# A change to a kernel

A Trainium2 kernel in raw Bass. Each change is traced through the code before it is run; then its result is given, and at the end why.

## The inputs

From the reference program:

~~~python
kernel_name = 'mk_vit_tower_d2_tok_img256_r4_d0c51f'
~~~

The reference program's inputs, by name, type and shape:

~~~text
x: float32 [64, 64, 64, 3]
L0_tok_fc0_w: float32 [3, 64]
L0_tok_fc0_b: float32 [64]
L0_tok_w1r: float32 [4, 64, 64, 16, 16]
L0_tok_w1i: float32 [4, 64, 64, 16, 16]
L0_tok_w2r: float32 [4, 64, 64, 16, 16]
L0_tok_w2i: float32 [4, 64, 64, 16, 16]
L0_tok_pw_w: float32 [4, 64, 64]
L0_tok_pw_b: float32 [4, 64]
L0_tok_gamma: float32 [4, 64]
L0_tok_beta: float32 [4, 64]
L0_tok_fc1_w: float32 [64, 128]
L0_tok_fc1_b: float32 [128]
L0_tok_fc2_w: float32 [128, 1]
L0_tok_fc2_b: float32 [1]
L0_attn_t: float32 [4]
L0_attn_w_qkv: float32 [64, 384]
L0_attn_mem_kv: float32 [2, 4, 32, 4]
L0_attn_w_out: float32 [128, 64]
L0_attn_b_out: float32 [64]
L0_attn_g_out: float32 [64]
L0_attn_g_pre: float32 [64]
L0_ffn_Wg: float32 [8, 64]
L0_ffn_bg: float32 [8]
L0_ffn_W1: float32 [8, 256, 64]
L0_ffn_b1: float32 [8, 256]
L0_ffn_W2: float32 [8, 64, 256]
L0_ffn_b2: float32 [8, 64]
L1_attn_Wq: float32 [64, 64]
L1_attn_bq: float32 [64]
L1_attn_Wk: float32 [64, 64]
L1_attn_bk: float32 [64]
L1_attn_Wv: float32 [64, 64]
L1_attn_bv: float32 [64]
L1_attn_Wo: float32 [64, 64]
L1_attn_bo: float32 [64]
L1_ffn_gate_w: float32 [64, 16]
L1_ffn_gate_b: float32 [16]
L1_ffn_w1: float32 [16, 64, 128]
L1_ffn_b1: float32 [16, 128]
L1_ffn_w2: float32 [16, 128, 64]
L1_ffn_b2: float32 [16, 64]
L1_ffn_gamma: float32 [64]
L1_ffn_beta: float32 [64]
~~~

## The kernel

This version passes the check below. Parts that the changes do not touch are left out, as marked.

~~~python
from contextlib import ExitStack
import numpy as np
import concourse.bass as bass
from concourse import mybir
F32 = mybir.dt.float32
F16 = mybir.dt.float16
ACT = mybir.ActivationFunctionType
ALU = mybir.AluOpType
AX = mybir.AxisListType
P = 128
C = 64
S = 64
PX = S * S
M1, M2 = 16, 16
K1 = 2 * M1
L = 4
CH = 4
NCH = K1 // CH
MC = CH * M2
Q = 4
GI = 2 * Q
BK = 512
EPS = 1e-5
ENGINES = 5
NU = 2 * NCH
ACC = P + 4 * NU + 1
def dft_constants():
# ... lines 28 to 41 left out
    part = np.stack([np.stack([cs, sn], 1), np.stack([sn, -cs], 1)], 0)
# ... lines 43 to 45 left out
    hc, hs = np.cos(h_ang).reshape(2, 32, K1), np.sin(h_ang).reshape(2, 32, K1)
# ... lines 47 to 51 left out
    dc = np.zeros((1, 4 * 2 * K1))
    dc[0, 0] = dc[0, K1] = 1
# ... lines 54 to 65 left out
def tower_layout(x, fc0_w, fc0_b, w1r, w1i, w2r, w2i, pw_w):
    x, fc0_w, fc0_b, pw_w, w1r, w1i, w2r, w2i = (
        np.asarray(t) for t in (x, fc0_w, fc0_b, pw_w, w1r, w1i, w2r, w2i))
    B = x.shape[0]
# ... lines 70 to 89 left out
def build(nc, d, B, out):
    NP, NG = B // 2, B // GI
    MB = 16
    NB = B // MB
    with ExitStack() as ctx:
        def sem(name):
# ... lines 96 to 102 stand in the diff
        ident = sb("ident", [P, P])
        fwq = sb("fwq", [P, 4 * M2])
        ghq = sb("ghq", [P, 8 * K1])
# ... lines 106 to 121 stand in the diff
        bn = sb("bn", [P, 32])
        acc = sb("acc", [P, ACC])
        acc_w = sb("acc_w", [P, ACC])
# ... lines 125 to 132 stand in the diff
        fc1 = sb("fc1", [P, P])
# ... lines 134 to 140 stand in the diff
            assert off + n <= ARENA, (off, shape)
            v = arena[0:parts, off:off + n]
            if len(shape) == 2:
                v = v.rearrange("p (a b) -> p a b", a=shape[0])
            if len(shape) == 3:
                v = v.rearrange("p (a b c) -> p a b c", a=shape[0], b=shape[1])
            if len(shape) == 4:
                v = v.rearrange("p (a b c e) -> p a b c e", a=shape[0], b=shape[1], c=shape[2])
            return v
        banks = ctx.enter_context(nc.psum_tensor("bank", [P, 8, BK], F32))
        bank = [banks[:, i, :] for i in range(8)]
        phase_done = sem("phase_done")
        zeroed = sem("zeroed")
        waited = {e.engine: sem(f"waited_{n}") for n, e in (
            ("sync", nc.sync), ("tensor", nc.tensor), ("scalar", nc.scalar), ("vector", nc.vector), ("gpsimd", nc.gpsimd))}
# ... lines 156 to 168 left out
        fc0_done, fc0_first, fc0_second = sem("fc0_done"), sem("fc0_first"), sem("fc0_second")
        spec0_stored = [sem("spec0_stored_first"), sem("spec0_stored_others")]
        pw0_copied = sem("pw0_copied")
        gram_done, gram_step = sem("gram_done"), sem("gram_step")
        even_loaded, even_step, even_stored = sem("even_loaded"), sem("even_step"), sem("even_stored")
        S0 = 2 * MC * C
# ... lines 175 to 177 left out
        S0 += 768 * NQ + 2048
        v0 = at(S0, B, K1)
        S0 += B * K1
        f0m = at(S0, 4, P)
# ... lines 182 to 189 stand in the diff
        def sync_spectrum0(sp):
            sp.dma_start(g0, d["c_g0"]).then_inc(x0_loaded[0], 16)
            for j, (a, b) in enumerate(X0_LOADS):
# ... lines 193 to 205 stand in the diff
                pe.wait_ge(x0_loaded[x0_load_of[i]], X0_COUNT[x0_load_of[i]])
                if i > 0:
# ... lines 208 to 214 left out
            def cols0(i):
# ... lines 216 to 218 left out
                for k in range(4):
                    part, wh = k // 2, k % 2
# ... lines 221 to 248 left out
                if (i, 1) in ROUND_AT:
                    channels0(ROUND_AT[i, 1])
# ... lines 251 to 272 stand in the diff
            def cols_out(i):
                dve.wait_ge(cols0_done, i + 1)
                dve.tensor_copy(v0[:, 8 * i:8 * i + 8, :].rearrange("p b k -> p (b k)"), bank[2 + i % 2][:, 0:256]).then_inc(cols0_copied, 1)
            def rows_out(i):
# ... lines 277 to 279 left out
                dve.tensor_copy(z0[i % 2][0:96], banks[0:96, 0:2, :].rearrange("p a (b x) -> p (a b) x", b=2)
                                ).then_inc(rows0_copied, 1)
            def channels_out(r):
                dve.wait_ge(fc0_done, 2 * r + 1)
# ... lines 284 to 291 stand in the diff
                if (i, 0) in ROUND_AT:
                    channels_out(ROUND_AT[i, 0])
# ... lines 294 to 299 left out
            dve.wait_ge(gram_done, 1)
            for u in range(2):
                half_p = slice(u * C, (u + 1) * C)
                dve.tensor_copy(wx[half_p, :], bank[0][half_p, u * C:(u + 1) * C]).then_inc(pw0_copied, 1)
# ... lines 304 to 318 stand in the diff
        N_CONST = 16 * (5 + 2 + 12 + 3 + 3)
        def scalar_spectrum0(act):
            act.dma_start(f0c, d["c_f0"]).then_inc(cols_loaded, 16)
            for u in range(2):
                act.dma_start(z0[u][96:97], d["c_dc"].rearrange("a (q x) -> a q x", q=1).to_broadcast([1, 4, 256])
# ... lines 324 to 330 stand in the diff
            for u in range(2):
                act.dma_start(fb2[u * C:(u + 1) * C, :], d["c_fb2"]).then_inc(const_loaded, 16)
            act.wait_ge(zeroed, 2)
            for u in range(2):
                half_p = slice(u * C, (u + 1) * C)
                act.dma_start(fc0b[half_p, :], d["fc0_b"].rearrange("(c a) -> c a", a=1)).then_inc(const_loaded, 16)
                act.dma_start(fc0t[half_p, C * u:C * u + 3], d["fc0_t"]).then_inc(const_loaded, 16)
                act.dma_start(pw[half_p, u * C:(u + 1) * C], d["pw_t"][0]).then_inc(const_loaded, 16)
                act.dma_start(wst[half_p, :], d["pw_t"][0]).then_inc(const_loaded, 16)
# ... lines 340 to 344 left out
            for r in range(4 * NB):
                act.wait_ge(fc0_done, 2 * r + 2)
# ... lines 347 to 357 stand in the diff
                cols = slice(k * EV * C, (k + 1) * EV * C)
                if n > 0:
                    pool.wait_ge(even_stored, 16 * n)
                pool.dma_start(ev_w, d["w_modes"][l, 0, :, k * EV:(k + 1) * EV].rearrange("p m o -> p (m o)")).then_inc(even_loaded, 16)
                pool.dma_start(ev_t, d["w_turned"][l, :, k * EV:(k + 1) * EV].rearrange("p m o -> p (m o)")).then_inc(even_loaded, 16)
                a = C if k * EV == M1 else 0
                pool.wait_ge(even_loaded, 32 * n + 32)
                pool.tensor_scalar(ev_w[:, a:], ev_w[:, a:], 0.5, None, ALU.mult).then_inc(even_step, 1)
                pool.tensor_scalar(ev_t, ev_t, sign[:], None, ALU.mult).then_inc(even_step, 1)
                pool.wait_ge(even_step, 3 * n + 2)
                pool.tensor_tensor(ev_w[:, a:], ev_w[:, a:], ev_t[:, a:], ALU.add).then_inc(even_step, 1)
                pool.wait_ge(even_step, 3 * n + 3)
                pool.dma_start(w_even[l, :, cols], ev_w).then_inc(even_stored, 16)
# ... lines 371 to 378 stand in the diff
            pool.memset(ones[:], 1.0).then_inc(zeroed, 1)
            pool.wait_ge(zeroed, 6)
            pool.memset(sign[0:C, :], 0.5).then_inc(zeroed, 1)
            pool.wait_ge(zeroed, 7)
            pool.memset(sign[C:P, :], -0.5).then_inc(zeroed, 1)
            pool.wait_ge(zeroed, 8)
# ... lines 385 to 394 left out
        prod_done, prod_copied, crossed, s_squared = sem("prod_done"), sem("prod_copied"), sem("crossed"), sem("s_squared")
        mix_open, mix_done, mixed_turned = sem("mix_open"), sem("mix_done"), sem("mixed_turned")
        mixed_stored = [sem("mixed_stored_even"), sem("mixed_stored_odd")]
        bn_step, bn_sum, bn_root = sem("bn_step"), sem("bn_sum"), sem("bn_root")
        HB = C // 2
        W_AT = 0
        S_AT = W_AT + 3 * MC * C
        R_AT = S_AT + 3 * B * MC
# ... lines 403 to 420 stand in the diff
            return l * (S_USES[c % 3] * 16) + (c // 3 * 16 + 16)
        def load_weights(sp, l, c):
            sp.dma_start(w_sb[c % 3], d["w_modes"][l, c]).then_inc(w_loaded[c % 3], 16)
        def load_modes(sp, l, c):
            sp.dma_start(w_sb[0][:, K1:], d["w_modes"][l, c, :, K1:]).then_inc(w_loaded[0], 16)
        def load_even(sp, l):
            sp.dma_start(w_sb[0][:, 0:K1].rearrange("p m o -> p (m o)"), w_even[l]).then_inc(w_loaded[0], 16)
        def sync_mix(sp, l, first, final=False):
# ... lines 429 to 436 left out
            def store(c):
                sp.wait_ge(mixed_turned, (l * NCH + c) * 4 + 4)
                sp.sem_inc(waited[sp.engine], 1)
                for t in range(4):
                    row = t % 2 * C + t // 2 * HB
# ... lines 442 to 471 left out
        def tensor_mix(pe, l):
            def product(n):
                c, v = n // 2, n % 2
                if v == 0:
                    pe.wait_ge(real_down, l * NCH + c + 1)
                    pe.wait_ge(imag_up, l * NCH + c + 1)
# ... lines 478 to 481 left out
                if n > 1:
                    pe.wait_ge(mixed_turned, (l * NU + n - 1) * 2)
                    pe.sem_inc(waited[pe.engine], 1)
                z = both(c)
# ... lines 486 to 521 stand in the diff
                                    mm.then_inc(mix_open, 1)
                mm.then_inc(mix_done, 1)
            product(0)
            for n in range(NU):
# ... lines 526 to 528 left out
            pe.wait_ge(bn_step, l * BN_STEPS + 4)
            pe.sem_inc(waited[pe.engine], 1)
            pe.matmul(bank[0][:, 0:2], half[:], bn[:, 8:10], start=True, stop=True).then_inc(bn_sum, 1)
        def scalar_mix(act, l, first):
            def rotate(c):
                act.wait_ge(s_loaded[c % 3], s_count(l, c))
                act.sem_inc(waited[act.engine], 1)
# ... lines 536 to 562 stand in the diff
            act.sem_inc(waited[act.engine], 1)
            act.activation(bn[:, 14:15], bn[:, 13:14], ACT.Sqrt).then_inc(bn_root, 1)
        BN_STEPS = 12
        def vector_mix(dve, l, first):
            def rotate(c):
                dve.wait_ge(s_loaded[c % 3], s_count(l, c))
                dve.sem_inc(waited[dve.engine], 1)
# ... lines 570 to 605 stand in the diff
            base = l * BN_STEPS
            dve.wait_ge(layer_loaded, l * 96 + 96)
            dve.wait_ge(crossed, (l * NU + NU) * 2)
            dve.sem_inc(waited[dve.engine], 1)
            dve.tensor_tensor(acc_p[:], acc[:], acc_w[:], ALU.mult).then_inc(bn_step, 1)
            dve.scalar_tensor_tensor(out=bn[:, 9:10], in0=dc[:, 1:2], scalar=0.5, in1=dc[:, 0:1], op0=ALU.mult, op1=ALU.add).then_inc(bn_step, 1)
            dve.wait_ge(bn_step, base + 2)
            dve.tensor_reduce(bn[:, 8:9], acc_p[:], AX.X, ALU.add).then_inc(bn_step, 1)
# ... lines 614 to 630 left out
        NS = 4
# ... lines 632 to 636 left out
        next_done, evicted, squared = sem("next_done"), sem("evicted"), sem("squared")
        px_turned = sem("px_turned")
        wdft_done, wdft_turned, hdft_done, hdft_turned = (
            sem("wdft_done"), sem("wdft_turned"), sem("hdft_done"), sem("hdft_turned"))
        spec_stored = sem("spec_stored")
        grp = [at(u * PX, M2, GI, HB) for u in range(2)]
        a2 = [at(2 * PX + u * PX // 2, C, 2, M1) for u in range(2)]
        F_AT = 3 * PX
        pb = [at(F_AT + k * PX, 2, PX // 2) for k in (2, 0, 3, 1)]
        F_AT += NS * PX
        hT = [at(F_AT + u * PX, 2, HB, 2, 32) for u in range(2)]
        F_AT += 2 * PX
# ... lines 649 to 657 stand in the diff
        QUAD = [slice(32 * i, 32 * i + 32) for i in range(4)]
        chunk = lambda p, T: pb[p % NS][:, :, T * BK:(T + 1) * BK]
        slot = lambda s: banks[:, 2 * s:2 * s + 2, :]
        def load_group(sp, l, g, cs):
            if g > 1:
                sp.wait_ge(rows_done, (l * NP + (g - 1) * Q) * 2)
# ... lines 664 to 699 left out
        def turn_rows(dve, l, p, hc, s):
# ... lines 701 to 703 left out
            dve.transpose(a2[p % 2].rearrange("p (v c) a m -> p v (c a m)", v=2)[:, :, hc * 512:(hc + 1) * 512],
                          slot(s)).then_inc(rows_turned, 1)
        def add_p(dve, l, p, T, s):
            if T == 0:
                dve.wait_ge(p_loaded[p % NS], l * (USES * 16) + (USES * 16 + p // NS * 16 + 16))
                dve.sem_inc(waited[dve.engine], 1)
# ... lines 710 to 716 stand in the diff
                sp.sem_inc(spec_stored, 16)
            def store(p):
                sp.wait_ge(evicted, (l * NP + p) * 4 + 4)
                sp.sem_inc(waited[sp.engine], 1)
                for i in range(2):
                    sp.dma_start(y_dram[p].rearrange("(v c) (i x) -> i c v x", v=2, i=2)[i], pb[p % NS][CHAN[i]]).then_inc(p_stored[p % NS], 16)
# ... lines 723 to 728 stand in the diff
                else:
                    load_pair(sp, l, p)
# ... lines 731 to 738 stand in the diff
                    load_piece(sp, l, n)
                if n > 1 and (n - 2) % Q == Q - 1:
                    store_spectra((n - 2) // Q)
                if n == NP - 2:
                    load_modes(sp, l + 1, 0)
                    if first:
                        sp.wait_ge(even_stored, 16 * N_EVEN * L)
# ... lines 746 to 760 left out
            sp.wait_ge(spec_stored, l * (NG * 16) + (NG * 16 + 16))
            sp.sem_inc(waited[sp.engine], 1)
        def tensor_fuse(pe, l, first):
# ... lines 764 to 770 stand in the diff
                n = l * NP + p
                if T == 0:
                    pe.wait_ge(rows_turned, n * 2 + 2)
                    if p > 0:
# ... lines 775 to 786 stand in the diff
                    for i in range(2):
                        for v in range(2):
                            mm = pe.matmul(bank[2 * Y_SLOT[T] + i][CHAN[v], :], wx[CHAN[i], :], pb[p % NS][CHAN[i], v, T * BK:(T + 1) * BK],
                                           start=False, stop=True, tile_position=(i * C, v * C))
                mm.then_inc(y_done, 1)
            def next_of(p, T):
                n = l * NP + p
                if p == 0 and T == 0:
                    pe.wait_ge(pw_loaded, l * 32 + 32)
                    pe.sem_inc(waited[pe.engine], 1)
                pe.wait_ge(h_made, n * 4 + T + 1)
# ... lines 798 to 807 stand in the diff
                        mm = pe.matmul(bank[2 * NEXT_SLOT[T] + v][CHAN[i], :], wst[CHAN[v], :], pb[p % NS][CHAN[v], i, T * BK:(T + 1) * BK],
                                       start=True, stop=True, tile_position=(v * C, i * C))
                mm.then_inc(next_done, 1)
            def w_dft(p, i):
# ... lines 812 to 819 stand in the diff
                        for c in range(4):
                            mm = pe.matmul(bank[4 + g][QUAD[c], 0:256], fwq[QUAD[g], s * 32:(s + 1) * 32],
                                           hT[p % 2][QUAD[g], i, :, s, c * CQ:(c + 1) * CQ],
                                           start=(s == 0), stop=(s == 1), tile_position=(32 * g, 32 * c))
                mm.then_inc(wdft_done, 1)
# ... lines 825 to 832 stand in the diff
                    for j in range(4):
                        ro, v = j // 2, j % 2
                        col = (k * 2 + ro) * K1
                        for c in range(4):
                            mm = pe.matmul(bank[4 + c][QUAD[j], 256:512], ghq[QUAD[c], col:col + K1],
                                           t1[p % 2][QUAD[c], hh * 2 + v, :, :, ri * M2:(ri + 1) * M2],
                                           start=(k == 0), stop=(k == 3), tile_position=(32 * c, 32 * j))
# ... lines 840 to 871 stand in the diff
                if first:
                    act.wait_ge(y_done, n * 4 + T + 1)
                    act.activation(chunk(p, T), slot(Y_SLOT[T]), ACT.Gelu, bias=shift[:], scale=scale[:]).then_inc(h_made, 1)
                else:
                    act.wait_ge(y_added, n * 4 + T + 1)
                    act.activation(chunk(p, T), chunk(p, T), ACT.Gelu, bias=shift[:], scale=scale[:]).then_inc(h_made, 1)
            def evict(p, T):
                n = l * NP + p
                act.wait_ge(px_turned, n * 4 + T + 1)
# ... lines 881 to 903 stand in the diff
            def add(p, T):
                if not first:
                    add_p(dve, l, p, T, Y_SLOT[T])
            def px_turn(p, T):
                n = l * NP + p
                dve.wait_ge(h_made, n * 4 + T + 1)
                if T == 0 and p > 1:
                    dve.wait_ge(wdft_done, n * 2 - 2)
                dve.transpose(hT[p % 2].rearrange("p i h s c -> p i (h s c)")[:, :, T * BK:(T + 1) * BK], chunk(p, T)).then_inc(px_turned, 1)
            def w_turn(p, i):
# ... lines 914 to 917 left out
                dve.transpose(t1[p % 2][:, :, i].rearrange("p g c k -> p g (c k)"),
                              banks[:, 4:8, 0:256].rearrange("p g (h c) -> p g c h", c=CQ)).then_inc(wdft_turned, 1)
            def h_turn(p):
                g, q = p // Q, p % Q
                dve.wait_ge(hdft_done, l * NP + p + 1)
# ... lines 923 to 929 stand in the diff
            for n in range(NP + 2):
                now, before, after = n < NP, 0 < n <= NP, n + 1 < NP
# ... lines 932 to 960 stand in the diff
            gpsimd_negate(pool, l + 1)
            if first:
# ... lines 963 to 965 left out
                pool.wait_ge(even_stored, 16 * N_EVEN * L)
# ... lines 967 to 992 left out
        def tensor_last(pe):
# ... lines 994 to 1002 left out
            def y_of(p, T):
                if T == 0:
                    pe.wait_ge(rows_turned, R + p * 2 + 2)
                    if p > 0:
                        pe.wait_ge(y_added, A + p * 4)
                if T == 1:
                    pe.wait_ge(y_added, A + p * 4 + 1)
                if T > 1:
                    if p < NP - 1:
                        pe.wait_ge(rows_turned, R + p * 2 + 1 + T)
                    else:
                        pe.wait_ge(y_added, A + p * 4 + T)
                spectral(pe, p, T, 0, True).then_inc(y_done, 1)
            def first(k, i):
# ... lines 1017 to 1026 left out
            def second(k):
# ... lines 1028 to 1032 left out
                for j in range(4):
                    i, v = j // 2, j % 2
                    mm = pe.matmul(bank[6 + g % 2][32 * j:32 * j + 32, :], win[:, 31 - w:63 - w],
                                   gb[(2 * k + i) % NB_G][:, v * BK:(v + 1) * BK], start=(w == 0), stop=(w == 15),
                                   tile_position=(0, 32 * j))
# ... lines 1038 to 1041 left out
            for n in range(NP + 1):
                now, before, after = n < NP, n > 0, n + 1 < NP
# ... lines 1044 to 1071 left out
        def scalar_last(act):
            A = (L - 1) * NP * 4
            def gelu(p, T):
                act.wait_ge(y_added, A + p * 4 + T + 1)
                act.activation(chunk(p, T), chunk(p, T), ACT.Gelu, bias=shift[:], scale=scale[:]).then_inc(h_made, 1)
# ... lines 1077 to 1175 left out
        def sync_load_weights(sp):
            load = lambda dst, src: sp.dma_start(dst, src).then_inc(tail_loaded, 16)
            row = lambda name: d[name].rearrange("(a c) -> a c", a=1)
# ... lines 1179 to 1211 left out
        def vector_norm(dve, k, src, dst, after=None):
# ... lines 1213 to 1228 left out
            def scale(h):
# ... lines 1230 to 1247 left out
        RMS, NRMS = steps("square", "sumsq", "root", "floor", "inverse", "scale")
# ... lines 1249 to 1511 left out
        comb_dram = [nc.dram_tensor(f"comb{m}", [(E0, E1)[m], TG * BK], F32, kind="Internal").ap() for m in range(2)]
# ... lines 1513 to 1539 left out
        def sync_comb(sp, m):
# ... lines 1541 to 1545 left out
            def load(g):
# ... lines 1547 to 1549 left out
                for h in range(2):
                    part = slice(h * pairs // 2, (h + 1) * pairs // 2)
# ... lines 1552 to 1563 left out
        def vector_ones(dve, keep):
            def after(h):
# ... lines 1566 to 1636 left out
        def tensor_experts(pe, m):
# ... lines 1638 to 1649 left out
            def second(i):
# ... lines 1651 to 1654 left out
                for a in range(2):
                    mm = pe.matmul(bank[6 + G % 2][a * C:(a + 1) * C, :], w2[m][:, (i % ST // H * 2 + a) * H + i % H, :],
                                   hid[n % 4][:, a * BK:(a + 1) * BK], start=(i % ST == 0), stop=(a == 1 and i % ST == ST - 1),
                                   tile_position=(0, a * C))
                mm.then_inc(ex_used, 1)
            def bias(G):
                pe.matmul(bank[6 + G % 2][0:C, :], b2[m], combT[0:E, G, :], start=False, stop=True,
                          tile_position=(0, 0)).then_inc(y_sum, 1)
# ... lines 1663 to 1747 left out
        def tensor_self(pe):
            def project(g):
                u = g % 2
                for j in range(2):
                    pe.matmul(lane_bank[u][1][PAR[j], :], selfw[C:P, j * C:(j + 1) * C], xT2[C:P, g, :], start=True, stop=True,
                              tile_position=(C, j * C))
# ... lines 1754 to 2085 left out
    B = x.shape[0]
# ... lines 2087 to 2090 left out
~~~

## The check

Each version is built for the chip and then run in the instruction-level simulator with its race detector on. The run must end, and the outputs must be finite and agree with the reference within bounds. A version can fail by a data race, a semaphore race, a deadlock, NaN or inf, wrong values, a read of memory that it has not written, or a refusal by the build. The simulator fills memory that was never written with NaN and refuses most reads of bytes that still belong to an earlier tile.

## Change 1, to the kernel above

~~~diff
--- before.py
+++ after.py
@@ -96,7 +96,7 @@
             return ctx.enter_context(nc.semaphore(name))
         def sb(name, shape):
             return ctx.enter_context(nc.sbuf_tensor(name, shape, F32))
-        spec_in = nc.dram_tensor("spec_in", [NCH, P, B, MC], F32, kind="Internal").ap()
+        spec_in = nc.dram_tensor("spec_in", [NCH, P, NG, MC * GI], F32, kind="Internal").ap()
         spec_out = nc.dram_tensor("spec_out", [NCH, P, NG, 2, GI * C // 2], F32, kind="Internal").ap()
         y_dram = nc.dram_tensor("y_dram", [NP, P, PX], F32, kind="Internal").ap()
         w_even = nc.dram_tensor("w_even", [L, P, K1 * C], F32, kind="Internal").ap()
@@ -106,16 +106,13 @@
         ga = sb("ga", [P, 2 * S])
         fb2 = sb("fb2", [P, 2 * S])
         half = sb("half", [P, P])
-        pw = sb("pw", [P, P])
         wx = sb("wx", [P, C])
-        wxd = sb("wxd", [3, P])
         wst = sb("wst", [P, C])
         wneg = sb("wneg", [P, C])
         pwb = sb("pwb", [P, 1])
         pwx = sb("pwx", [P, 1])
         gamma = sb("gamma", [P, 1])
         beta = sb("beta", [P, 1])
-        fc0t = sb("fc0t", [P, P])
         fc0b = sb("fc0b", [P, 1])
         scale = sb("scale", [P, 1])
         shift = sb("shift", [P, 1])
@@ -125,8 +122,6 @@
         acc_p = sb("acc_p", [P, ACC])
         dc = sb("dc", [P, 2])
         sel = sb("sel", [96, 3])
-        same = sb("same", [96, 96])
-        gram = sb("gram", [96, 96])
         gram_x = sb("gram_x", [96, 3])
         ones = sb("ones", [P, 1])
         sign = sb("sign", [P, 1])
@@ -134,7 +129,7 @@
         fc1b = sb("fc1b", [P, 1])
         fc2 = sb("fc2", [P, 1])
         fc2b = sb("fc2b", [P, 1])
-        ARENA = 46208
+        ARENA = 47232
         arena = sb("arena", [P, ARENA])
         def at(off, *shape, parts=P):
             n = int(np.prod(shape))
@@ -182,8 +177,13 @@
         f0c = at(S0 + 512, 4, P, parts=97)
         g0 = at(S0 + 1024, P)
         S0 += 1024 + P
-        spec0 = [at(S0 + t * NCH * MB * MC, NCH, MB, 2, K1) for t in range(3)]
-        assert S0 + 3 * NCH * MB * MC <= ARENA - 1152
+        spec0 = [at(S0 + t * NCH * MB * MC, NCH, MB * MC) for t in range(3)]
+        by_image = lambda t, k: spec0[t % 3][:, k].rearrange("p (g r k b) -> p r g b k", g=MB // GI, r=2, k=K1)
+        S0 += 3 * NCH * MB * MC
+        fc0t, pw, wxd = at(S0, P), at(S0 + P, P), at(S0 + 2 * P, P, parts=3)
+        same, gram = at(S0 + 3 * P, 96, parts=96), at(S0 + 3 * P + 96, 96, parts=96)
+        EV_AT = ARENA - 2176
+        assert S0 + 3 * P + 192 <= EV_AT
         ROUND_AT = {(i, h): (i - 3) * 2 + h for i in range(3, NQ + 1) for h in range(2)}
         LAST = len(ROUND_AT)
         fc0_set = lambda r: 4 if r <= LAST or r % 2 == 0 else 0
@@ -193,13 +193,13 @@
                 sp.dma_start(x0_all[:, 4 * a:4 * b], d["x_rows"][4 * a:4 * b].rearrange("q p x -> p q x")).then_inc(x0_loaded[j], 16)
             load_modes(sp, 0, 0)
             load_weights(sp, 0, 1)
-            sp.wait_ge(even_stored, 64)
-            load_even(sp, 0)
             for t in range(NB):
                 sp.wait_ge(fc0_first, 4 * t + 4)
                 sp.wait_ge(fc0_second, 4 * t + 4)
-                sp.dma_start(spec_in[:, :, t * MB:(t + 1) * MB, :].rearrange("h p b m -> p h (b m)"),
-                             spec0[t % 3].rearrange("p h b m k -> p h (b m k)")).then_inc(spec0_stored[min(t, 1)], 16)
+                gs = slice(t * MB // GI, (t + 1) * MB // GI)
+                sp.dma_start(spec_in[:, :, gs].rearrange("h p g x -> p h (g x)"), spec0[t % 3]).then_inc(spec0_stored[min(t, 1)], 16)
+            sp.wait_ge(even_stored, 64)
+            load_even(sp, 0)
             sp.wait_ge(spec0_stored[1], 16 * (NB - 1))
         def tensor_spectrum0(pe):
             def rows0(i):
@@ -251,22 +251,23 @@
             for r in range(LAST, 4 * NB):
                 channels0(r)
             pe.wait_ge(const_loaded, N_CONST)
+            pe.wait_ge(zeroed, 8)
             pe.wait_ge(fc0_first, 4 * NB)
             pe.wait_ge(fc0_second, 4 * NB)
-            pe.matmul(bank[0][:, 0:P], fc0t[:], pw[:], start=True, stop=True)
-            pe.matmul(bank[1][:, 0:1], pw[:], fc0b[:], start=True, stop=True).then_inc(gram_done, 1)
+            pe.matmul(bank[0][:, 0:P], fc0t, pw, start=True, stop=True)
+            pe.matmul(bank[1][:, 0:1], pw, fc0b[:], start=True, stop=True).then_inc(gram_done, 1)
             for i in range(4 * NQ):
                 for wh in range(2):
                     x = x0_all[:, i, wh * 96:(wh + 1) * 96]
                     mm = pe.matmul(bank[2][0:96, 0:96], x, x, start=(i == 0 and wh == 0), stop=(i == 4 * NQ - 1 and wh == 1))
             mm.then_inc(gram_done, 1)
             pe.wait_ge(gram_step, 1)
-            pe.matmul(bank[4][0:96, 0:3], gram[:], sel[:], start=True, stop=True).then_inc(gram_done, 1)
+            pe.matmul(bank[4][0:96, 0:3], gram, sel[:], start=True, stop=True).then_inc(gram_done, 1)
             pe.wait_ge(gram_step, 2)
             pe.matmul(bank[5][0:3, 0:3], gram_x[:], sel[:], start=True, stop=True).then_inc(gram_done, 1)
             pe.wait_ge(gram_step, 3)
             pe.wait_ge(pw0_copied, 5)
-            pe.matmul(bank[6][0:3, 0:P], gram_x[0:3], wxd[:], start=True, stop=True).then_inc(gram_done, 1)
+            pe.matmul(bank[6][0:3, 0:P], gram_x[0:3], wxd, start=True, stop=True).then_inc(gram_done, 1)
             pe.wait_ge(gram_step, 4)
             pe.matmul(bank[7][:, 0:1], acc_p[0:3, 0:P], ones[0:3], start=True, stop=True).then_inc(gram_done, 1)
         def vector_spectrum0(dve):
@@ -284,8 +285,9 @@
                 if r == 12:
                     dve.wait_ge(spec0_stored[0], 16)
                 k, b = r % 4 * 2, fc0_set(r)
-                dve.tensor_copy(spec0[r // 4 % 3][:, k].rearrange("p b r k -> p r b k"),
-                                banks[:, b:b + 2, :].rearrange("p r (b k) -> p r b k", b=MB)).then_inc(fc0_first, 1)
+                for h in range(2):
+                    i = dve.tensor_copy(by_image(r // 4, k)[:, h], banks[:, b + h, :].rearrange("p (g b k) -> p g b k", g=MB // GI, b=GI))
+                i.then_inc(fc0_first, 1)
             for i in range(NQ + 1):
                 if i < NQ:
                     rows_out(i)
@@ -304,15 +306,16 @@
                 dve.tensor_copy(wxd[:, u * C:(u + 1) * C], bank[0][0:3, 0:C]).then_inc(pw0_copied, 1)
             dve.tensor_copy(pwx[:], bank[1][:, 0:1]).then_inc(pw0_copied, 1)
             dve.wait_ge(const_loaded, N_CONST)
+            dve.wait_ge(zeroed, 8)
             dve.wait_ge(gram_done, 2)
-            dve.tensor_tensor(gram[:], bank[2][0:96, 0:96], same[:], ALU.mult).then_inc(gram_step, 1)
+            dve.tensor_tensor(gram, bank[2][0:96, 0:96], same, ALU.mult).then_inc(gram_step, 1)
             dve.wait_ge(gram_done, 3)
             dve.tensor_copy(gram_x[:], bank[4][0:96, 0:3]).then_inc(gram_step, 1)
             dve.wait_ge(gram_done, 4)
             dve.tensor_copy(gram_x[0:3], bank[5][0:3, 0:3]).then_inc(gram_step, 1)
             dve.wait_ge(gram_done, 5)
             dve.wait_ge(pw0_copied, 5)
-            dve.tensor_tensor(acc_p[0:3, 0:P], bank[6][0:3, 0:P], wxd[:], ALU.mult).then_inc(gram_step, 1)
+            dve.tensor_tensor(acc_p[0:3, 0:P], bank[6][0:3, 0:P], wxd, ALU.mult).then_inc(gram_step, 1)
             dve.wait_ge(gram_done, 6)
             dve.tensor_scalar(acc[:, 0:1], bank[7][:, 0:1], 0.5, None, ALU.mult).then_inc(gram_step, 1)
             dve.wait_ge(gram_step, 5)
@@ -324,7 +327,7 @@
                               ).then_inc(cols_loaded, 16)
             act.dma_start(f0m, d["fc0_modes"]).then_inc(cols_loaded, 16)
             loads = [(ident[:], "c_ident"), (fwq[:], "c_fw_q"), (ghq[:], "c_gh_q"), (ga[:], "c_ga"), (half[:], "c_half"),
-                     (sel[:], "c_sel"), (same[:], "c_same")]
+                     (sel[:], "c_sel"), (same, "c_same")]
             for dst, name in loads:
                 act.dma_start(dst, d[name]).then_inc(const_loaded, 16)
             act.dma_start(acc_w[:], d["c_acc"].to_broadcast([P, ACC])).then_inc(const_loaded, 16)
@@ -347,11 +350,12 @@
                 if r == 12:
                     act.wait_ge(spec0_stored[0], 16)
                 k, b = r % 4 * 2 + 1, fc0_set(r) + 2
-                act.activation(spec0[r // 4 % 3][:, k].rearrange("p b r k -> p r b k"),
-                               banks[:, b:b + 2, :].rearrange("p r (b k) -> p r b k", b=MB), ACT.Copy).then_inc(fc0_second, 1)
+                for h in range(2):
+                    i = act.activation(by_image(r // 4, k)[:, h], banks[:, b + h, :].rearrange("p (g b k) -> p g b k", g=MB // GI, b=GI), ACT.Copy)
+                i.then_inc(fc0_second, 1)
         EV = 8
         N_EVEN = K1 // EV
-        ev_w, ev_t = at(ARENA - 1152, EV * C), at(ARENA - 1152 + EV * C, EV * C)
+        ev_w, ev_t = at(EV_AT, EV * C), at(EV_AT + EV * C, EV * C)
         def gpsimd_even(pool, l):
             for k in range(N_EVEN):
                 n = l * N_EVEN + k
@@ -371,8 +375,8 @@
         def gpsimd_negate(pool, n):
             pool.tensor_scalar(wneg[C:P, :], wst[C:P, :], -1.0, None, ALU.mult).then_inc(negated, 1)
         def gpsimd_spectrum0(pool):
-            pool.memset(fc0t[:], 0.0).then_inc(zeroed, 1)
-            pool.memset(pw[:], 0.0).then_inc(zeroed, 1)
+            pool.memset(fc0t, 0.0).then_inc(zeroed, 1)
+            pool.memset(pw, 0.0).then_inc(zeroed, 1)
             pool.memset(bn[:], 0.0).then_inc(zeroed, 1)
             pool.memset(acc[:], 0.0).then_inc(zeroed, 1)
             pool.memset(dc[:], 0.0).then_inc(zeroed, 1)
@@ -403,18 +407,19 @@
         M_AT = R_AT + 2 * B * MC
         X_AT = M_AT + 4 * B * HB
         w_sb = [at(W_AT + u * MC * C, MC, C) for u in range(3)]
-        s_sb = [at(S_AT + u * B * MC, B, MC) for u in range(3)]
-        r_sb = [at(R_AT + u * B * MC, B, MC) for u in range(2)]
+        s_sb = [at(S_AT + u * B * MC, NG, MC * GI) for u in range(3)]
+        r_sb = [at(R_AT + u * B * MC, NG, MC * GI) for u in range(2)]
         m_sb = [at(M_AT + 2 * u * B * HB, NG, 2, GI * HB) for u in range(2)]
         x2 = [at(X_AT + 4 * BK * v, 4 * BK) for v in range(2)]
         junk = at(X_AT + 8 * BK, 2 * BK)
         junk_dc = at(X_AT + 10 * BK, 2 * B)
         ROW = (slice(0, C), slice(C, P))
+        quarter = lambda v, h: banks[:, 4 * v + 2 * h:4 * v + 2 * h + 2, :].rearrange("p q x -> p (q x)")
         W_USES = [len(range(u, NCH, 3)) + (u == 0) for u in range(3)]
         S_USES = [len(range(u, NCH, 3)) for u in range(3)]
         def both(c):
             s_at, r_at = S_AT + c % 3 * B * MC, R_AT + c % 2 * B * MC
-            return at(s_at, 2, r_at - s_at)[:, :, 0:B * MC].rearrange("p r (b m) -> p r b m", b=B)
+            return at(s_at, 2, r_at - s_at)[:, :, 0:B * MC].rearrange("p r (g m b) -> p r g m b", g=NG, m=MC)
         def w_count(l, c):
             return l * (W_USES[c % 3] * 16) + (c // 3 * 16 + 16 + (16 if c % 3 == 0 else 0))
         def s_count(l, c):
@@ -486,36 +491,33 @@
                 for q in range(4):
                     for h in range(2):
                         m0 = v * K1 + h * M1 + 4 * q
-                        if q % 2 == 0:
-                            mm = pe.matmul(bank[4 * v + q][ROW[h], :], wst[ROW[0], :],
-                                           z[ROW[0], :, :, m0:m0 + 4].rearrange("p r b m -> p m r b"),
-                                           start=True, stop=True, tile_position=(0, h * C))
-                        else:
-                            o = bank[4 * v + q][ROW[h], :].rearrange("p (k r b) -> p k r b", k=4, r=2)
-                            for r in range(2):
-                                mm = pe.matmul(o[:, :, r, :], (wst, wneg)[r][ROW[1], :],
-                                               z[ROW[1], 1 - r, :, m0:m0 + 4].rearrange("p b m -> p m b"),
-                                               start=True, stop=True, tile_position=(C, h * C))
-                mm.then_inc(prod_done, 1)
+                        o = bank[4 * v + q][ROW[h], :].rearrange("p (k r g b) -> p r g k b", k=4, r=2, g=NG)
+                        for r in range(2):
+                            part = z[ROW[0], r] if q % 2 == 0 else z[ROW[1], 1 - r]
+                            w = wst[ROW[0], :] if q % 2 == 0 else (wst, wneg)[r][ROW[1], :]
+                            mm = pe.matmul(o[:, r], w, part[:, :, m0:m0 + 4, :].rearrange("p g m b -> p g (m b)"),
+                                           start=True, stop=True, tile_position=(q % 2 * C, h * C))
+                    if q % 2 == 1:
+                        mm.then_inc(prod_done, 1)
             def spectra(n):
                 c, v = n // 2, n % 2
                 z = both(c)
                 if v == 0:
                     pe.wait_ge(w_loaded[c % 3], w_count(l, c))
-                pe.wait_ge(prod_copied, l * NU + n + 1)
-                pe.sem_inc(waited[pe.engine], 1)
                 for turn in range(4):
                     pair, swap = turn % 2, turn // 2
-                    if swap == 1:
+                    if swap == 0:
+                        pe.wait_ge(prod_copied, (l * NU + n) * 2 + pair + 1)
+                    else:
                         pe.wait_ge(mix_open, (l * NU + n) * 4 + 2 * pair + 2)
-                        pe.sem_inc(waited[pe.engine], 1)
+                    pe.sem_inc(waited[pe.engine], 1)
                     for k in range(4):
                         for h in range(2):
                             for row in range(2):
                                 q = 2 * pair + (row + swap) % 2
                                 mode = v * K1 + h * M1 + 4 * q + k
                                 mm = pe.matmul(bank[4 * v + q][ROW[h], k * 2 * B:(k + 1) * 2 * B],
-                                               w_sb[c % 3][ROW[row], mode, :], z[ROW[row], :, :, mode],
+                                               w_sb[c % 3][ROW[row], mode, :], z[ROW[row], :, :, mode, :],
                                                start=(swap == 0 and k == 0), stop=(swap == 1 and k == 3),
                                                tile_position=(row * C, h * C))
                                 if swap == 0 and k == 3 and h == 1:
@@ -536,27 +538,31 @@
                 if c > 1:
                     act.wait_ge(mix_done, (l * NCH + c) * 2 - 2)
                 act.activation(r_sb[c % 2][0:C], s_sb[c % 3][C:P], ACT.Copy, scale=-1.0).then_inc(imag_up, 1)
-            def copy_product(n):
+            def copy_product(n, h):
                 v = n % 2
-                act.wait_ge(prod_done, l * NU + n + 1)
-                act.activation(x2[v], banks[:, 4 * v:4 * v + 4, :].rearrange("p q x -> p (q x)"), ACT.Copy, scale=2.0).then_inc(prod_copied, 1)
-            def square(n):
-                v = n % 2
-                act.wait_ge(mix_done, l * NU + n + 1)
+                act.wait_ge(prod_done, (l * NU + n) * 2 + h + 1)
                 act.sem_inc(waited[act.engine], 1)
-                if n == 0:
+                act.activation(x2[v][:, 2 * BK * h:2 * BK * (h + 1)], quarter(v, h), ACT.Copy, scale=2.0).then_inc(prod_copied, 1)
+            def square(n, h):
+                if h == 0:
+                    act.wait_ge(mix_done, l * NU + n + 1)
+                else:
+                    act.wait_ge(crossed, (l * NU + n) * 2 + 1)
+                act.sem_inc(waited[act.engine], 1)
+                if n == 0 and h == 0:
                     act.activation(junk_dc[C:P], bank[0][C:P, 0:2 * B], ACT.Square, accum_out=acc[C:P, ACC - 1:ACC])
-                for h in range(2):
-                    act.wait_ge(s_squared, (l * NU + n) * 2 + h)
-                    act.sem_inc(waited[act.engine], 1)
-                    act.activation(junk, banks[:, 4 * v + 2 * h:4 * v + 2 * h + 2, :].rearrange("p q x -> p (q x)"), ACT.Square,
-                                   accum_out=acc[:, P + 2 * n + h:P + 2 * n + h + 1]).then_inc(s_squared, 1)
+                act.wait_ge(s_squared, (l * NU + n) * 2 + h)
+                act.sem_inc(waited[act.engine], 1)
+                act.activation(junk, quarter(n % 2, h), ACT.Square, accum_out=acc[:, P + 2 * n + h:P + 2 * n + h + 1]).then_inc(s_squared, 1)
             rotate(0)
-            copy_product(0)
+            for h in range(2):
+                copy_product(0, h)
             for n in range(NU):
-                square(n)
+                square(n, 0)
                 if n + 1 < NU:
-                    copy_product(n + 1)
+                    for h in range(2):
+                        copy_product(n + 1, h)
+                square(n, 1)
                 if n % 2 == 0 and n // 2 + 1 < NCH:
                     rotate(n // 2 + 1)
             act.wait_ge(bn_step, l * BN_STEPS + 7)
@@ -570,36 +576,42 @@
                 if c > 1:
                     dve.wait_ge(mix_done, (l * NCH + c) * 2 - 2)
                 dve.tensor_copy(r_sb[c % 2][C:P], s_sb[c % 3][0:C]).then_inc(real_down, 1)
-            def cross(n):
+            def cross(n, h):
                 v = n % 2
-                for h in range(2):
-                    dve.wait_ge(s_squared, (l * NU + n) * 2 + h + 1)
+                if h == 1:
+                    dve.wait_ge(mix_done, l * NU + n + 1)
+                    dve.wait_ge(prod_copied, (l * NU + n) * 2 + 2)
+                else:
+                    dve.wait_ge(s_squared, (l * NU + n) * 2 + 1)
+                dve.sem_inc(waited[dve.engine], 1)
+                if n == 0 and h == 0:
+                    dve.tensor_reduce(dc[0:C, 0:1], bank[0][0:C, 0:B], AX.X, ALU.add)
+                    dve.tensor_reduce(dc[0:C, 1:2], x2[0][0:C, 0:B], AX.X, ALU.add).then_inc(bn_step, 1)
+                    dve.wait_ge(bn_step, l * BN_STEPS + 1)
                     dve.sem_inc(waited[dve.engine], 1)
-                    if n == 0 and h == 0:
-                        dve.tensor_reduce(dc[0:C, 0:1], bank[0][0:C, 0:B], AX.X, ALU.add)
-                        dve.tensor_reduce(dc[0:C, 1:2], x2[0][0:C, 0:B], AX.X, ALU.add).then_inc(bn_step, 1)
-                        dve.wait_ge(bn_step, l * BN_STEPS + 1)
-                        dve.sem_inc(waited[dve.engine], 1)
-                        if first:
-                            dve.scalar_tensor_tensor(out=dc[0:C, 1:2], in0=pwx[0:C], scalar=-2.0 * B * PX, in1=dc[0:C, 1:2],
-                                                     op0=ALU.mult, op1=ALU.add)
-                            dve.scalar_tensor_tensor(out=acc[0:C, 1:2], in0=pwx[0:C], scalar=-2.0, in1=dc[0:C, 0:1],
-                                                     op0=ALU.mult, op1=ALU.mult)
-                    p2 = x2[v][:, 2 * BK * h:2 * BK * (h + 1)]
-                    i = P + 2 * NU + 2 * n + h
-                    dve.scalar_tensor_tensor(out=p2, in0=banks[:, 4 * v + 2 * h:4 * v + 2 * h + 2, :].rearrange("p q x -> p (q x)"), scalar=1.0, in1=p2,
-                                             op0=ALU.mult, op1=ALU.mult, accum_out=acc[:, i:i + 1]).then_inc(crossed, 1)
+                    if first:
+                        dve.scalar_tensor_tensor(out=dc[0:C, 1:2], in0=pwx[0:C], scalar=-2.0 * B * PX, in1=dc[0:C, 1:2],
+                                                 op0=ALU.mult, op1=ALU.add)
+                        dve.scalar_tensor_tensor(out=acc[0:C, 1:2], in0=pwx[0:C], scalar=-2.0, in1=dc[0:C, 0:1],
+                                                 op0=ALU.mult, op1=ALU.mult)
+                p2 = x2[v][:, 2 * BK * h:2 * BK * (h + 1)]
+                i = P + 2 * NU + 2 * n + h
+                dve.scalar_tensor_tensor(out=p2, in0=quarter(v, h), scalar=1.0, in1=p2, op0=ALU.mult, op1=ALU.mult,
+                                         accum_out=acc[:, i:i + 1]).then_inc(crossed, 1)
             def turn(n):
                 c, v = n // 2, n % 2
                 if v == 0 and c > 1:
                     dve.wait_ge(mixed_stored[c % 2], l * (NCH * 32) + (c // 2 * 64))
                     dve.sem_inc(waited[dve.engine], 1)
+                dve.wait_ge(s_squared, (l * NU + n) * 2 + 2)
+                dve.sem_inc(waited[dve.engine], 1)
                 modes = banks[:, 4 * v:4 * v + 4, :].rearrange("p q (k r b) -> p b r (q k)", k=4, r=2)
                 for j in range(2):
                     dve.transpose(m_sb[c % 2][:, 4 * j:4 * j + 4, v, :], modes[:, 32 * j:32 * j + 32]).then_inc(mixed_turned, 1)
             rotate(0)
             for n in range(NU):
-                cross(n)
+                cross(n, 1)
+                cross(n, 0)
                 turn(n)
                 if n % 2 == 0 and n // 2 + 1 < NCH:
                     rotate(n // 2 + 1)
@@ -649,9 +661,10 @@
         CQ = 8
         t1 = [at(F_AT + u * 2048, 4, 2, CQ, 32) for u in range(2)]
         F_AT += 4096
-        xs = at(F_AT, NCH, GI, 2, K1)
+        xs = at(F_AT, NCH, 2, K1, GI)
         F_AT += NCH * GI * 2 * K1
-        assert F_AT <= ARENA - 1152
+        assert F_AT <= EV_AT
+        junk_p = at(ARENA - 2 * BK, 2 * BK)
         hpx = lambda v: v.rearrange("p (h x) -> p h x", h=2)
         HPX = PX // 2
         CHAN = (slice(0, C), slice(C, P))
@@ -710,7 +723,7 @@
             dve.wait_ge(y_done, (l * NP + p) * 4 + T + 1)
             dve.tensor_tensor(chunk(p, T), slot(s), chunk(p, T), ALU.add).then_inc(y_added, 1)
         ROWS_SLOT = (0, 1)
-        Y_SLOT = (0, 0, 1, 0)
+        Y_SLOT = (0, 1, 1, 0)
         NEXT_SLOT = (0, 1, 1, 1)
         def sync_fuse(sp, l, first):
             if first:
@@ -723,6 +736,7 @@
             def load(p):
                 if p >= NS:
                     sp.wait_ge(p_stored[p % NS], l * (USES * 32) + p // NS * 32)
+                    sp.wait_ge(squared, (l * NP + p - NS) * 4 + 4)
                     sp.sem_inc(waited[sp.engine], 1)
                 if first:
                     load_x(sp, p)
@@ -731,8 +745,7 @@
             def store_spectra(g):
                 sp.wait_ge(hdft_turned, (l * NP + g * Q + Q) * 2)
                 sp.sem_inc(waited[sp.engine], 1)
-                sp.dma_start(spec_in[:, :, g * GI:(g + 1) * GI, :].rearrange("h p b m -> p h (b m)"),
-                             xs.rearrange("p h b m k -> p h (b m k)")).then_inc(spec_stored, 16)
+                sp.dma_start(spec_in[:, :, g].rearrange("h p x -> p h x"), xs.rearrange("p h m k b -> p h (m k b)")).then_inc(spec_stored, 16)
             load_group(sp, l, 0, slice(NCH - 1, NCH))
             for n in range(NP + 2):
                 if n < NP:
@@ -764,7 +777,7 @@
             drained = h_made if first else y_added
             def rows_of(p, hc):
                 if p > 0:
-                    pe.wait_ge(drained, (l * NP + p) * 4 - 2 + hc)
+                    pe.wait_ge(drained, (l * NP + p) * 4 - 3 + 2 * hc)
                     pe.sem_inc(waited[pe.engine], 1)
                 rows(pe, l, p, hc, ROWS_SLOT[hc])
             def y_of(p, T):
@@ -775,12 +788,15 @@
                         pe.wait_ge(drained, n * 4)
                     if first:
                         pe.wait_ge(p_loaded[p % NS], p // NS * 32 + 32)
-                if T == 1:
-                    pe.wait_ge(drained, n * 4 + 1)
-                if T == 2 and p > 0:
-                    pe.wait_ge(squared, n * 4)
+                if T == 1 and p > 0:
+                    pe.wait_ge(evicted, n * 4 - 1)
+                if T == 2:
+                    if p > 0:
+                        pe.wait_ge(evicted, n * 4)
+                    else:
+                        pe.wait_ge(drained, n * 4 + 2)
                 if T == 3:
-                    pe.wait_ge(squared, n * 4 + 1)
+                    pe.wait_ge(evicted, n * 4 + 1)
                 pe.sem_inc(waited[pe.engine], 1)
                 mm = spectral(pe, p, T, Y_SLOT[T], not first)
                 if first:
@@ -798,10 +814,15 @@
                 if T < 2:
                     if p < NP - 1:
                         pe.wait_ge(rows_turned, n * 2 + 3 + T)
+                    elif T == 1:
+                        pe.wait_ge(drained, n * 4 + 3)
+                if T == 2:
+                    pe.wait_ge(evicted, n * 4 + 2)
+                if T == 3:
+                    if p < NP - 1:
+                        pe.wait_ge(drained, n * 4 + 6)
                     else:
-                        pe.wait_ge(drained, n * 4 + 2 + T)
-                else:
-                    pe.wait_ge(squared, n * 4 + T)
+                        pe.wait_ge(evicted, n * 4 + 3)
                 pe.sem_inc(waited[pe.engine], 1)
                 for i in range(2):
                     for v in range(2):
@@ -812,8 +833,10 @@
                 n = l * NP + p
                 if i == 0:
                     pe.wait_ge(px_turned, n * 4 + 4)
-                if p > 0 or i > 0:
-                    pe.wait_ge(wdft_turned, n * 2 + i)
+                    if p > 0:
+                        pe.wait_ge(hdft_turned, n * 2)
+                else:
+                    pe.wait_ge(wdft_turned, n * 2 + 1)
                 pe.sem_inc(waited[pe.engine], 1)
                 for s in range(2):
                     for g in range(4):
@@ -825,8 +848,6 @@
             def h_dft(p):
                 n = l * NP + p
                 pe.wait_ge(wdft_turned, n * 2 + 2)
-                if p > 0:
-                    pe.wait_ge(hdft_turned, n * 2)
                 pe.sem_inc(waited[pe.engine], 1)
                 for k in range(4):
                     hh, ri = k // 2, k % 2
@@ -840,32 +861,32 @@
                 mm.then_inc(hdft_done, 1)
             rows_of(0, 0)
             rows_of(0, 1)
-            for n in range(NP + 1):
-                now, before, after = n < NP, n > 0, n + 1 < NP
+            for n in range(NP + 2):
+                now, before, after = n < NP, 0 < n <= NP, n + 1 < NP
                 if now:
                     y_of(n, 0)
-                if before:
-                    next_of(n - 1, 2)
-                if now:
                     y_of(n, 1)
+                if n > 1:
+                    h_dft(n - 2)
                 if before:
                     next_of(n - 1, 3)
                 if after:
                     rows_of(n + 1, 0)
+                if now:
+                    y_of(n, 2)
                 if before:
                     w_dft(n - 1, 0)
                 if now:
-                    y_of(n, 2)
                     next_of(n, 0)
                 if after:
                     rows_of(n + 1, 1)
-                if before:
-                    w_dft(n - 1, 1)
                 if now:
                     y_of(n, 3)
                     next_of(n, 1)
                 if before:
-                    h_dft(n - 1)
+                    w_dft(n - 1, 1)
+                if now:
+                    next_of(n, 2)
         def scalar_fuse(act, l, first):
             def gelu(p, T):
                 n = l * NP + p
@@ -881,23 +902,34 @@
                 act.wait_ge(next_done, n * 4 + T + 1)
                 act.sem_inc(waited[act.engine], 1)
                 act.activation(chunk(p, T), slot(NEXT_SLOT[T]), ACT.Copy).then_inc(evicted, 1)
-                act.activation(slot(NEXT_SLOT[T]), slot(NEXT_SLOT[T]), ACT.Square, accum_out=acc[:, p * 4 + T:p * 4 + T + 1]).then_inc(squared, 1)
+            def square(p, T):
+                n = l * NP + p
+                act.wait_ge(evicted, n * 4 + T + 1)
+                act.wait_ge(squared, n * 4 + T)
+                act.sem_inc(waited[act.engine], 1)
+                act.activation(junk_p.rearrange("p (i x) -> p i x", i=2), chunk(p, T), ACT.Square,
+                               accum_out=acc[:, p * 4 + T:p * 4 + T + 1]).then_inc(squared, 1)
             for n in range(NP + 1):
                 now, before = n < NP, n > 0
                 if before:
                     evict(n - 1, 1)
+                    evict(n - 1, 2)
+                    gelu(n - 1, 3)
+                    square(n - 1, 0)
                 if now:
                     gelu(n, 0)
                 if before:
-                    evict(n - 1, 2)
+                    square(n - 1, 1)
                 if now:
                     gelu(n, 1)
                 if before:
                     evict(n - 1, 3)
+                    square(n - 1, 2)
                 if now:
                     gelu(n, 2)
                     evict(n, 0)
-                    gelu(n, 3)
+                if before:
+                    square(n - 1, 3)
         def vector_fuse(dve, l, first):
             if first:
                 dve.sem_inc(y_added, 4 * NP)
@@ -923,7 +955,7 @@
                 if q == 0:
                     dve.wait_ge(spec_stored, l * (NG * 16) + (g * 16 + 16))
                 for b in range(2):
-                    dve.transpose(xs[:, :, b * Q + q, :, :],
+                    dve.transpose(xs[:, :, :, :, b * Q + q],
                                   banks[:, 4:8, 256 + b * 128:256 + (b + 1) * 128].rearrange("p q (c k) -> p k q c", c=CQ)).then_inc(hdft_turned, 1)
             turn_rows(dve, l, 0, 0, ROWS_SLOT[0])
             turn_rows(dve, l, 0, 1, ROWS_SLOT[1])
@@ -932,29 +964,26 @@
                 if now:
                     add(n, 0)
                 if before:
-                    px_turn(n - 1, 2)
+                    px_turn(n - 1, 3)
+                if now:
+                    add(n, 1)
+                    px_turn(n, 0)
                 if n > 1:
                     h_turn(n - 2)
-                if now:
-                    add(n, 1)
-                if before:
-                    px_turn(n - 1, 3)
                 if after:
                     turn_rows(dve, l, n + 1, 0, ROWS_SLOT[0])
                 if now:
                     add(n, 2)
+                    px_turn(n, 1)
                 if before:
                     w_turn(n - 1, 0)
-                if now:
-                    px_turn(n, 0)
                 if after:
                     turn_rows(dve, l, n + 1, 1, ROWS_SLOT[1])
                 if now:
+                    px_turn(n, 2)
                     add(n, 3)
                 if before:
                     w_turn(n - 1, 1)
-                if now:
-                    px_turn(n, 1)
         def gpsimd_fuse(pool, l, first):
             pool.wait_ge(pw_loaded, l * 32 + 32)
             pool.sem_inc(waited[pool.engine], 1)
~~~

### Trace

1. Hunks in order.
   - `spec_in` becomes [NCH, P, NG, MC*GI].
   - `pw`, `wxd`, `fc0t`, `same` and `gram` move into the arena, ARENA grows to 47232, and `EV_AT` is new.
   - `spec0` is filled through `by_image`, two copies per round; `load_even` moves after the spectrum stores; `zeroed` 8 waits are added.
   - Mix: `s_sb`/`r_sb`/`both` are regrouped as (g m b); `product` is rewritten; `prod_done`/`prod_copied` count two per n; `square`/`cross` take opposite halves; `turn` gains an `s_squared` wait.
   - Fuse: `xs` is reordered, `junk_p` added, `Y_SLOT` becomes (0,1,1,0). PE, scalar and vector orders and slot waits change. The square leaves PSUM and reads `chunk`; `load` waits on `squared`.

2. Sizes. The 512-column bank as k=4, r=2, B gives B=64, so NG=8, NP=32, NB=4, NU=16.
   - Mix: weights 12288, s 24576, r 32768, m 40960, x2 45056, `junk` 46080, `junk_dc` 46208, inside ARENA.
   - Fuse: 12288, pb to 28672, hT to 36864, t1 to 40960, xs to 45056. `EV_AT` = 47232−2176 = 45056, so the assert holds exactly.
   - `junk_p` is [46208, 47232), past the ev tiles, which end at 46080.
   - Spectrum: with NQ=8, from `8 * i` over 64 images, S0 reaches 8192+8192+2048+1152=19584, then 44160 after `spec0`; plus 576 is 44736, under 45056.

3. SBUF bytes. The arena takes 188928. The printed small tensors sum to about 7132: the nine matrices 4096, the three acc tensors 2316, fc1 512, the remainder 208. The total is near 196060, against about 212992 usable per partition on the Trainium skill's SBUF page. It fits.

4. Are the moved constants written before they are read? `fc0t` and `pw` are memset (zeroed 1, 2); the DMAs wait `zeroed, 2`; PE and vector wait `const_loaded` and `zeroed, 8`. Eight increments are printed: fc0t, pw, bn, acc, dc, ones and two for sign. `wxd` is covered by `pw0_copied, 5`, `gram` by `gram_step, 1`. Reachable and complete.

5. Layout. `by_image` splits 1024 as g2 r2 k32 b8; the source bank is g2 b8 k32 = 512. Mode m = r·32+k, then image. `xs` is (NCH, 2, K1, GI), the same order, and `both` reads "g m b". The producers and the readers printed agree. The s load itself is left out; its two sides would both be [P, 8, 512].
   `fc0_first` is raised only by the second copy of a pair. VectorE and ScalarE queues are strict FIFO and each pair sits on one engine, so count 4t+4 still covers both.

6. `product`. `o[:, r]` is [64, 8, 4, 8] with strides 8, 128, 1; the moving side is [64, 8, 32], 256 elements in g, m, b order. Both walk g, then mode, then image. Does the second `start=True` in one bank damage the first? It clears bits and leaves data, by the Trainium skill's PSUM page, and nothing accumulates onto r=0. Each q has its own bank, so the row tiles do not share one. `spectra` then starts afresh on that bank.

7. Mix counts. n=0: `prod_done` is 1 after q=1 and 2 after q=3; `copy_product(0,h)` waits h+1; `spectra` pair waits 1, 2. n=15, l=0: the waits are 31 and 32. PE may write banks 0–1 while scalar copies banks 2–3; these are different banks.
   After `mix_done` n+1, scalar squares half 0 while vector crosses half 1. `square(n,1)` waits `crossed` 2n+1, and `cross(n,0)` waits `s_squared` 2n+1, so the halves swap. `turn` waits `s_squared` 2n+2. No shared bank.

8. Can mix deadlock? Scalar runs `copy_product(n+1)` before `square(n,1)`. That copy needs product n+1, which needs `turn(n-1)` and its rotate, both dependent only on `square(n-1,1)`, issued earlier. No cycle. The final read of `acc` follows `turn(15)`, which waited for all 32 squares.

9. Fuse slot 0 on PE: y0(n), rows0(n+1), next0(n), y3(n), y0(n+1).
   - rows0(n+1) waits `drained` 4n+1; next0 waits `rows_turned` 2n+3; y3 waits `evicted` 4n+1; y0(n+1) waits `drained` 4n+4.
   - At p=31 there is no rows0, and `h_made` 4n+1 already proves y0 drained.

10. Slot 1: y1(n), next3(n-1), y2(n), rows1(n+1), next1(n), next2(n).
    - y1 waits `evicted` 4n−1, which is next2(n−1). next3(n−1) waits `drained` 4n+2. y2 waits `evicted` 4n.
    - rows1 waits `drained` 4n+3, next1 `rows_turned` 2n+4, next2 `evicted` 4n+2.
    - p=0: y2 waits `drained` 2. p=31: next1 waits `drained` 4n+3 and next3 `evicted` 4n+3.
    - Scalar evicts in order 0,1,2,3 per pair, so each count names the intended one.

11. Fuse progress. n=0: scalar runs gelu 0, 1, 2 and evict 0, which frees y3. next2(0) waits `evicted` 2, supplied by evict(0,1) at the head of scalar's n=1; next1 precedes it on PE. n=5: next3(4) needs gelu(4,3) and the drain of y1(5); scalar does these before evict(4,3). `px_turn(4,3)` precedes add(5,1). w_dft(4,0) waits `hdft_turned` 10 local, from h_turn(3), earlier in vector's n=5. n=32: evict 1 and 2 and gelu 3 come before next3(31); n=33 runs h_dft(31) and h_turn(31). Nothing circles.

12. Banks 4–7. h_dft(p) waits `wdft_turned` 2p+2; w_dft(p+1,0) waits `hdft_turned` 2p+2; i=1 waits 2p+3 in that next pair. The removed `hdft_turned` wait is covered by the earlier w_dft(p,0). The four-step accumulation of h_dft is finished before another start in those banks.

13. New readers of pb. `square` waits `evicted` and the prior `squared`, so `junk_p` writes follow each other. Reload of pair p waits `squared` 4(p−4)+4. What of the last pairs, when mix reuses pb? pb[3] is [16384, 20480), inside `s_sb`, and square(31,3) is not behind `spec_stored`. The transition between phases is left out; `phase_done` and `ENGINES = 5` point to a meeting of all engines, but the line is unseen, so this is residual risk only.

14. Weighing: every printed slot, bank and count closes. The riskiest new access is `square` reading `chunk`, closed within a layer by `sp.wait_ge(squared, (l * NP + p - NS) * 4 + 4)`; the unseen phase change would give a data race if it did not order scalar before the s load. The forecast is a pass.

Verdict before the run: it passes the check (chance of passing: 77 in 100).

### Result

The version passed the check. It also gave the right result on a Trainium2 chip.

## Why change 1 passed

A near version failed with a data race:

~~~text
RaceCondition: Single-core race (core 0)
READ(ones) without proper synchronization with prior op WRITE(ones) which is Pool instruction #10, but this READ is only synchronized with Pool instructions through #6.
Prior Instruction I-42432 :  PL Memset out=[dt.float32@ones_set:[[1, 128], [1, 1]]] mode=Const constant=1065353216  update:S[zeroed]++1
Current Instruction I-2110 :  PE Matmult wait:S[gram_step]>=4 out=[dt.float32@bank_set+3584:[[4096, 128], [1, 1]]] in=[dt.float32@ones_set:[[1, 3], [1, 1]], dt.float32@acc_p_set:[[193, 3], [1, 128]]] start_tensor_calc=True stop_tensor_calc=True tile_size=(32, 128) tile_position=(0, 0)  update:S[gram_done]++1
~~~

From that version to this one:

~~~diff
--- before.py
+++ after.py
@@ -252,4 +252,5 @@
                 channels0(r)
             pe.wait_ge(const_loaded, N_CONST)
+            pe.wait_ge(zeroed, 8)
             pe.wait_ge(fc0_first, 4 * NB)
             pe.wait_ge(fc0_second, 4 * NB)
@@ -306,4 +307,5 @@
             dve.tensor_copy(pwx[:], bank[1][:, 0:1]).then_inc(pw0_copied, 1)
             dve.wait_ge(const_loaded, N_CONST)
+            dve.wait_ge(zeroed, 8)
             dve.wait_ge(gram_done, 2)
             dve.tensor_tensor(gram, bank[2][0:96, 0:96], same, ALU.mult).then_inc(gram_step, 1)
@@ -919,8 +921,8 @@
                 if before:
                     square(n - 1, 1)
-                    evict(n - 1, 3)
                 if now:
                     gelu(n, 1)
                 if before:
+                    evict(n - 1, 3)
                     square(n - 1, 2)
                 if now:
~~~

The weak spot is a moved wait. Earlier, `sp.wait_ge(even_stored, 64)` stood before the first `spec_in` store. At r == 12 vector and scalar waited on `spec0_stored[0]`, and PE then waited on `fc0_first` and `fc0_second`. That chain likely carried the Pool memsets, `ones` among them, to PE by accident; the order of Pool's calls is left out. The change puts `load_even` after the stores, so the chain is gone.

`pe.wait_ge(zeroed, 8)` replaces it: `pool.memset(ones[:], 1.0)` makes the sixth of eight printed increments, so eight covers it. Vector takes the same wait before it works on `gram` and `acc`.

The near version lacks both waits. It also runs `evict(n - 1, 3)` before `gelu(n, 1)`, although in the first layer `next_of(n - 1, 3)` waits for that gelu; this is a separate difference, which the message does not concern. The message names the pair: Pool's memset I-42432 writes `ones`, and PE matmul I-2110 reads it, ordered only through Pool instruction #6 while the write is #10. The `gram_step` wait on that matmul follows vector work, which was not ordered after the memset either.

The rule comes from the message: a read must be synchronized with the write of its bytes. The Trainium skill's architecture page agrees that engines synchronize only through semaphores. The vector wait without the PE wait is not run.

The trace in hindsight. Step 4 decided it in part: it cites `zeroed, 8` and counts eight increments, but applies them to the moved constants. It never asks who orders `ones` once `even_stored` moves, and step 14 puts the risk on `square` instead.

Step 8, "both dependent only on `square(n-1,1)`", is false: `turn` can also wait on `mixed_stored`, and the rotates wait on `s_loaded` and, for c > 1, `mix_done`. Step 11, "waits `hdft_turned` 10 local", is false: for p = 4 the wait is 8, which h_turn(0) to h_turn(3) supply. Also in step 11, "scalar does these" holds only in the first layer; later `drained` is `y_added`, raised by vector.

Step 13's doubt over the phase change rested on left-out lines; no race was reported there.

To carry over. When a change moves a wait to a later place on one queue, list every other engine that was ordered through it, down to small constants such as `ones`, and find the line that now orders each read after its write.
